# Two-layer graph neural network with neighbour aggregation over edge windows

A Trainium2 kernel in raw Bass, and a series of changes to it. Each change is traced through the code, then its result is given.

The kernel first sorts edges into windows: the vector engine packs a node code and a source index into one fp32 number per edge, shifts each window into place, and the tensor engine transposes the result. The flag `whole`, read at run time through `when`, chooses between phases that aggregate by these edge windows and a slower path in which `sum_over_edges` gathers, sums and scatters 125 edges at a time. Each phase walks G = 200 groups of 500 nodes. The sync engine loads and stores, the pool engine gathers rows into a ring of four buffers, and the vector, scalar and tensor engines normalise, multiply and split values into high and low parts. Counting semaphores order the engines inside a phase, and an `ExitStack` named `own` holds each section's buffers and semaphores.

## The inputs

The reference program's inputs, by name, type and shape:

~~~text
x: float32 [100000, 128]
src: int32 [50000]
dst: int32 [50000]
L0_gnn_w1: float32 [128, 256]
L0_gnn_b1: float32 [256]
L0_gnn_w2: float32 [256, 256]
L0_gnn_b2: float32 [256]
L0_gnn_w3: float32 [256, 256]
L0_gnn_b3: float32 [256]
L0_gnn_w4: float32 [256, 128]
L0_gnn_b4: float32 [128]
L1_gnn_W_self1: float32 [128, 256]
L1_gnn_W_neigh1: float32 [128, 256]
L1_gnn_b1: float32 [256]
L1_gnn_W_self2: float32 [256, 128]
L1_gnn_W_neigh2: float32 [256, 128]
L1_gnn_b2: float32 [128]
~~~

## The kernel

This version passes the check below. Parts that the changes do not touch are left out, as marked.

~~~python
from contextlib import ExitStack
import concourse.bass as bass
from concourse import mybir
from concourse.alu_op_type import AluOpType as ALU
F32 = mybir.dt.float32
F32R = mybir.dt.float32r
I32 = mybir.dt.int32
ACT = mybir.ActivationFunctionType
AX_X, AX_XY = mybir.AxisListType.X, mybir.AxisListType.XY
IN_F, HID = 128, 256
EPS = 1e-5
SUB = 125
PLACES = 4
GROUP = SUB * PLACES
COLS = 128
STATW = IN_F + 2
RING = 4
NOWHERE = 1 << 20
GPART = 100
HALVES = 2
SRC_BITS = 17
CODE0 = 84
# ... lines 23 to 27 left out
BY_EDGE = Windows(3, 42, 42)
BY_NODE = Windows(4, 31, 32)
def gnn_program(nc, x, src, dst, w1, b1, w2, b2, w3, b3, w4, b4, ws1, wn1, c1, ws2, wn2, c2, out):
    N, E = x.shape[0], src.shape[0]
    G = N // GROUP
    W = BY_EDGE.n
    T, TG = G * W, HALVES * W
    ER = E // SUB
    EPP = E // GPART
    RPP = EPP // SUB
    NOBODY = PLACES * BY_EDGE.step
    assert N == G * GROUP and G == HALVES * GPART and E == ER * SUB and EPP == RPP * SUB and G % (2 * RING) == 0
    PACK = 1 << SRC_BITS
    h1_rows = nc.dram_tensor("h1_rows", (N, HID), F32).ap()
    x1_rows = nc.dram_tensor("x1_rows", (N, STATW), F32).ap()
    z_rows = nc.dram_tensor("z_rows", (N, IN_F), F32).ap()
    part_rows = nc.dram_tensor("part_rows", (N, IN_F), F32).ap()
    sum_rows = nc.dram_tensor("sum_rows", (N, HID), F32).ap()
# ... lines 46 to 48 left out
    with ctx:
        def sb(name, shape, dt=F32, where=ctx):
            return where.enter_context(nc.sbuf_tensor(name, shape, dt))
        def sem(name, where=ctx):
            return where.enter_context(nc.semaphore(name))
# ... lines 54 to 65 left out
        W_IN = {"w1": w1, "ws1": ws1, "wn1": wn1}
        W_HID = {"w2": w2, "w3": w3, "w4": w4}
# ... lines 68 to 80 left out
        BW = at
        bias_r = sb("bias_r", [128, BW], F32R)
        rows = [sb(f"rows{q}", [128, PLACES, HID]) for q in range(RING)]
        idx_ring = [sb(f"idx_ring{q}", [128, PLACES], I32) for q in range(RING)]
        pick = [sb(f"pick{q}", [128, 512]) for q in range(RING)]
        banks = [ctx.enter_context(nc.psum_tensor(f"bank{i}", [128, 1024], F32)) for i in range(4)]
        def places(ps, b, used=SUB):
            return ps[:, 512 * b:512 * (b + 1)].rearrange("p (j c) -> p j c", c=COLS)[:, :, 0:used]
        with ExitStack() as own:
            st = lambda name, shape, dt=F32: sb(name, shape, dt, own)
            ss = lambda name: sem(name, own)
            bstage = st("bstage", [2, BW])
            bhi, blo = st("bhi", [2, BW], F32R), st("blo", [2, BW])
            dst_i = st("dst_i", [GPART, EPP], I32)
            edge_of = st("edge_of", [GPART, T], I32)
            edge_f = st("edge_f", [GPART, T])
            dst_f = st("dst_f", [GPART, RPP])
            below = st("below", [GPART, RPP, T])
            first_i, first = st("first_i", [GPART, TG], I32), st("first", [GPART, TG])
            nodes = st("nodes", [GPART, TG])
            row_f, row_i, row2_i = st("row_f", [GPART, TG]), st("row_i", [GPART, TG], I32), st("row2_i", [GPART, TG], I32)
            WIN = 252
            dwin, swin = st("dwin", [GPART, TG, WIN], I32), st("swin", [GPART, TG, WIN], I32)
            va, vb, vc = (st(n, [GPART, TG, WIN]) for n in ("va", "vb", "vc"))
            shift_f, shift_i = st("shift_f", [GPART, TG]), st("shift_i", [GPART, TG], I32)
            bit_i, bit, not_bit = st("bit_i", [GPART, TG], I32), st("bit", [GPART, TG]), st("not_bit", [GPART, TG])
            packed_i = st("packed_i", [GPART, TG, SUB], I32)
            slot_node = st("slot_node", [GPART, TG, SUB])
            rank, total, same = (st(n, [GPART, TG, SUB]) for n in ("rank", "total", "same"))
            tally, verdict, ones_sq = st("tally", [GPART, 2]), st("verdict", [128, 2]), st("ones_sq", [GPART, 128])
            pk_i = st("pk_i", [128, T], I32)
            nd_i, tmp_i, off_i, p0_i = (st(n, [128, T], I32) for n in ("nd_i", "tmp_i", "off_i", "p0_i"))
            ndf, bad, pf = (st(n, [128, T]) for n in ("ndf", "bad", "pf"))
            loaded = ss("su_loaded")
            wloaded = ss("su_wloaded")
# ... lines 116 to 131 left out
            def _(sp):
                sp.dma_start(dst_i[:], dst.rearrange("(p e) -> p e", p=GPART)).then_inc(loaded, 16)
                for n, w in {**W_IN, **W_HID}.items():
                    sp.dma_start(wf[n][:], w.rearrange("(k p) n -> p k n", p=128)).then_inc(wloaded, 16)
                for k, w in enumerate((ws2, wn2)):
                    sp.dma_start(wf["wo"][:, :, IN_F * k:IN_F * (k + 1)],
                                 w.rearrange("(k p) n -> p k n", p=128)).then_inc(wloaded, 16)
            @block.scalar
            def _(act):
                act.wait_ge(consts, 1)
                for n, b in (("b1", b1), ("b2", b2), ("b3", b3), ("b4", b4), ("c1", c1), ("c2", c2)):
                    lo = bias_at[n][0]
                    act.dma_start(bstage[:, lo:lo + b.shape[0]],
                                  b.rearrange("(o n) -> o n", o=1).broadcast_to([2, b.shape[0]])).then_inc(wloaded, 16)
                act.wait_ge(wloaded, 16 * (len(W_IN) + len(W_HID) + 2 + 6))
                for n in wf:
                    nc.scalar.activation(wh[n][:], wf[n][:], ACT.Copy)
                nc.scalar.activation(bhi[:], bstage[:], ACT.Copy).then_inc(hi_done, 1)
# ... lines 150 to 182 left out
            def _(pe):
                pe.wait_ge(cmp_done, 1)
                for g in range(TG):
                    for r in range(RPP):
                        last = nc.tensor.matmul(ps_cnt[0:GPART, g:g + 1], below[:, r, GPART * g:GPART * (g + 1)],
                                                iota_cols[0:GPART, 1:2], start=(r == 0), stop=(r == RPP - 1))
                last.then_inc(cnt_done, 1)
                pe.wait_ge(tallied, 1)
                nc.tensor.matmul(ps_cnt[:, 512:514], ones_sq[:], tally[:], start=True, stop=True).then_inc(summed, 1)
                pe.wait_ge(wins_ready, 1)
                for ps, win in ((ps_pk, va), (ps_w, total)):
                    for g in range(TG):
                        last = nc.tensor.transpose(ps[0:SUB, 128 * g:128 * g + GPART],
                                                   win[:, g, 0:SUB], ident[0:GPART, 0:GPART])
                last.then_inc(turned, 1)
            @block.vector
            def _(dve):
                count = [0]
                def then(ins):
                    count[0] += 1
                    ins.then_inc(dchain, 1)
                    dve.wait_ge(dchain, count[0])
                V = nc.vector
# ... lines 206 to 219 left out
                V.tensor_copy(row_i[:], row_f[:])
                V.tensor_scalar(row2_i[:], row_f[:], 1.0, None, ALU.add).then_inc(rows_ready, 1)
                dve.wait_ge(hi_done, 1)
                for n in wf:
# ... lines 224 to 226 left out
                V.scalar_tensor_tensor(out=bias_r[0:2, :], in0=blo[:], scalar=ident[0:2, 1:2], in1=bstage[:],
                                       op0=ALU.mult, op1=ALU.add)
                dve.wait_ge(win_in, 16 * 4 * TG)
                bc = lambda a, w: a.unsqueeze(2).broadcast_to([GPART, TG, w])
                then(V.tensor_tensor(va[:], dwin[:], bc(first[:], WIN), ALU.subtract))
# ... lines 232 to 235 left out
                then(V.tensor_tensor(vc[:], va[:], bc(nodes[:], WIN), ALU.is_lt))
                then(V.tensor_tensor(vb[:], vb[:], vc[:], ALU.mult))
                then(V.scalar_tensor_tensor(out=vc[:], in0=va[:], scalar=float(-NOBODY), in1=vb[:], op0=ALU.add, op1=ALU.mult))
                then(V.tensor_scalar(va[:], vc[:], float(NOBODY - CODE0), float(PACK), ALU.add, ALU.mult))
                then(V.tensor_tensor(vb[:], va[:], swin[:], ALU.add))
                a, b, width = vb, va, 252
                for k in (6, 5, 4, 3, 2, 1, 0):
                    width = SUB + (1 << k) - 1
                    then(V.tensor_scalar(bit_i[:], shift_i[:], k, 1, ALU.logical_shift_right, ALU.bitwise_and))
                    V.tensor_copy(bit[:], bit_i[:])
                    then(V.tensor_scalar(not_bit[:], bit_i[:], 1.0, None, ALU.is_lt))
                    V.tensor_tensor(vc[:, :, 0:width], a[:, :, 1 << k:(1 << k) + width], bc(bit[:], width), ALU.mult)
                    then(V.tensor_tensor(b[:, :, 0:width], a[:, :, 0:width], bc(not_bit[:], width), ALU.mult))
                    then(V.tensor_tensor(b[:, :, 0:width], vc[:, :, 0:width], b[:, :, 0:width], ALU.add))
                    a, b = b, a
                assert a is va
                then(V.tensor_copy(packed_i[:], va[:, :, 0:SUB]))
                then(V.tensor_scalar(packed_i[:], packed_i[:], SRC_BITS, None, ALU.arith_shift_right))
                then(V.tensor_scalar(slot_node[:], packed_i[:], float(CODE0), None, ALU.add))
                then(V.memset(rank[:], 1.0))
                sn = slot_node
                V.tensor_scalar(same[:], sn[:], float(NOBODY), None, ALU.is_lt)
                then(V.tensor_tensor(vb[:, :, 1:SUB], sn[:, :, 1:], sn[:, :, :SUB - 1], ALU.is_lt))
                V.tensor_reduce(tally[:, 0:1], same[:], AX_XY, ALU.add)
                V.tensor_reduce(tally[:, 1:2], vb[:, :, 1:SUB], AX_XY, ALU.add).then_inc(tallied, 1)
                dve.wait_ge(tallied, 1)
                for k in range(7):
                    s = 1 << k
                    then(V.tensor_tensor(same[:, :, s:], sn[:, :, s:], sn[:, :, :SUB - s], ALU.is_equal))
                    then(V.tensor_tensor(vb[:, :, s:SUB], same[:, :, s:], rank[:, :, :SUB - s], ALU.mult))
                    then(V.tensor_tensor(rank[:, :, s:], rank[:, :, s:], vb[:, :, s:SUB], ALU.add))
                for k in range(7):
                    s = 1 << k
                    then(V.tensor_tensor(same[:, :, s:], sn[:, :, s:], sn[:, :, :SUB - s], ALU.is_equal))
                    then(V.tensor_tensor(vb[:, :, s:SUB], same[:, :, s:], rank[:, :, s:], ALU.mult))
# ... lines 271 to 277 left out
                P = slice(0, SUB)
# ... lines 279 to 297 left out
        P = slice(0, SUB)
        V = nc.vector
        issued = sem("gathers_issued")
        def steps(eng, step, unroll=RING):
# ... lines 302 to 308 left out
            for k in range(ahead + n, G + 3):
                step(k, k)
        def product(out_ap, parts, first, last):
            done = None
            for n, (lh, ll, rh, rl) in enumerate(parts):
# ... lines 314 to 317 left out
        def feature_major(ps, w, xs, bias, blocks=2):
# ... lines 319 to 325 left out
            return done
        def node_major(out_of, width, wname, hi, lo, bias):
            b0 = bias_at[bias][0]
            for j in range(PLACES):
# ... lines 330 to 348 left out
        def window_of(win, pick_q, w):
            width = PLACES * win.span
            return pick_q[P, width * w:width * (w + 1)]
        def gathers(pool, bound, win, k, q, table, width, landed, copied):
            nc.gpsimd.tensor_copy(idx_ring[q][P, 0:win.n], idx_all[P, bass.ds(k * win.n, win.n)]).then_inc(copied, 1)
            wait(pool, copied, k + 1)
            pool.sem_inc(issued, 1)
            for w in range(win.n):
                nc.gpsimd.indirect_dma_start(
                    out=rows[q][P, w, 0:width], out_offset=None, in_=table,
                    in_offset=bass.IndirectOffsetOnAxis(ap=idx_ring[q][P, w:w + 1], axis=0),
                    bounds_check=bound, oob_is_err=False).then_inc(landed[q], 16)
        def when(eng, want):
            return eng.If(eng.value_load(whole[0:1, 0:1], min_val=0, max_val=1) == want)
        def used2(k, q, n):
            return (k - q) * (n // 2) + n
        def used4(k, q, n):
            return (k - q) * (n // RING) + n
        def phase1(win, table, width, edges):
            tag = f"p1{"ge"[edges]}_"
            with ExitStack() as own:
                st = lambda name, shape, dt=F32: sb(name, shape, dt, own)
                ss = lambda name: sem(name, own)
                xo = [st(f"{tag}x{q}", [128, PLACES, IN_F]) for q in range(RING)]
                hs = [st(f"{tag}h{q}", [128, PLACES, HID]) for q in range(2)]
                NS = PLACES + win.n
                stats = [st(f"{tag}stats{q}", [128, NS, 6]) for q in range(2)]
                msum, mdif, msq, var, dev, rstd, mean, nmr = (
                    [st(f"{tag}{n}{q}", [128, NS]) for q in range(2)]
                    for n in ("msum", "mdif", "msq", "var", "dev", "rstd", "mean", "nmr"))
                locs = [st(f"{tag}locs{q}", [128, PLACES]) for q in range(2)]
                x_in = [ss(f"{tag}x_in{q}") for q in range(RING)]
# ... lines 381 to 394 left out
                def _(sp):
                  with when(sp, edges):
                    def load(k, q):
                        sp.dma_start(xo[q][P], xg[k]).then_inc(x_in[q], 16)
                    def step(k, n):
                        q = (n - 3) % 2
                        if n + RING < G:
                            sp.wait_ge(s_T, k + 1)
                            load(k + RING, n % RING)
                        if n >= 3:
                            sp.wait_ge(s_hs, k - 2)
                            sp.dma_start(hg[k - 3], hs[q][P]).then_inc(h_out[q], 16)
                    sp.wait_ge(s_zero, 1)
                    for q in range(RING):
                        load(q, q)
                    steps(sp, step)
                    for q in range(2):
                        sp.wait_ge(h_out[q], 16 * (G // 2))
                @block.gpsimd
                def _(pool):
                  with when(pool, edges):
                    bound = pool.to_reg(N - 1)
                    def step(k, n):
                        if n + RING < G:
                            pool.wait_ge(s_T, k + 1)
                            gathers(pool, bound, win, k + RING, n % RING, table, width, r_in, copied)
                    for q in range(RING):
                        gathers(pool, bound, win, q, q, table, width, r_in, copied)
                    steps(pool, step)
                    for q in range(RING):
                        pool.wait_ge(r_in[q], 16 * win.n * (G // RING))
                @block.vector
                def _(dve):
                  with when(dve, edges):
                    CH = 4
                    def by(factor):
                        return (factor, ALU.is_equal, ALU.mult) if edges else (None, ALU.is_equal)
                    def prepare_a(k, q, r):
# ... lines 433 to 437 left out
                        for j in range(win.n):
                            last = V.bn_stats(stats[q][P, PLACES + j, :], rows[r][P, j, 0:IN_F])
                        last.then_inc(s_dve, 1)
                    def prepare_b(k, q, r):
                        s = stats[q]
                        dve.wait_ge(s_dve, k * CH + 1)
                        V.tensor_tensor(mdif[q][P], s[P, :, 1], s[P, :, 4], ALU.subtract)
                        V.tensor_tensor(msum[q][P], s[P, :, 1], s[P, :, 4], ALU.add)
                        V.tensor_tensor(var[q][P], s[P, :, 2], s[P, :, 5], ALU.add).then_inc(s_dve, 1)
                        dve.wait_ge(s_dve, k * CH + 2)
                        V.tensor_tensor(msq[q][P], mdif[q][P], mdif[q][P], ALU.mult)
                        V.tensor_scalar(mean[q][P], msum[q][P], 0.5, None, ALU.mult).then_inc(s_dve, 1)
                        dve.wait_ge(s_dve, k * CH + 3)
                        V.scalar_tensor_tensor(out=var[q][P], in0=msq[q][P], scalar=IN_F / 4.0, in1=var[q][P],
                                               op0=ALU.mult, op1=ALU.add).then_inc(s_var, 1)
                        for j in range(win.n if edges else 0):
                            V.tensor_scalar(rows[r][P, j, 0:IN_F], rows[r][P, j, 0:IN_F], mean[q][P, PLACES + j:PLACES + j + 1],
                                            0.0, ALU.subtract, ALU.max)
                    def prepare_c(k, q, r):
                        dve.wait_ge(s_dev, k + 1)
                        V.reciprocal(rstd[q][P], dev[q][P]).then_inc(s_dve, 1)
                        dve.wait_ge(s_dve, k * CH + 4)
                        V.scalar_tensor_tensor(out=nmr[q][P], in0=mean[q][P], scalar=-1.0, in1=rstd[q][P],
                                               op0=ALU.mult, op1=ALU.mult).then_inc(s_norm, 1)
# ... lines 462 to 465 left out
                    def step(k, n):
                        q = n % 2
                        if n < G:
                            dve.wait_ge(s_thi, k + 1)
                            wait(dve, s_A, k - 1)
                            V.tensor_tensor(tlo[q][:, 0, :].rearrange("p (j c) -> p j c", c=SUB), places(psT[q], 0),
                                            thi[q][:, 0, :].bitcast(F32).rearrange("p (j c) -> p j c", c=SUB),
                                            ALU.subtract).then_inc(s_tlo, 1)
                        if n + 2 < G:
                            prepare_a(k + 2, q, (n + 2) % RING)
                        if n + 2 < G:
                            prepare_b(k + 2, q, (n + 2) % RING)
                        if 1 <= n <= G:
                            dve.wait_ge(s_ahi, k)
                            wait(dve, s_H, k - 2)
                            V.scalar_tensor_tensor(out=alo[1 - q][:], in0=psA[:].rearrange("p (b c) -> p b c", c=512)[:, :, 0:GROUP],
                                                   scalar=0.0, in1=ahi[1 - q][:].bitcast(F32),
                                                   op0=ALU.max, op1=ALU.subtract).then_inc(s_alo, 1)
                        if n + 2 < G:
                            wait(dve, s_T, k - 1)
                            prepare_c(k + 2, q, (n + 2) % RING)
                    for q in range(RING):
                        last = V.memset(xo[q][96:128], 0.0)
                    last.then_inc(s_zero, 1)
                    for q in range(2):
                        prepare_a(q, q, q)
# ... lines 492 to 495 left out
                def _(act):
                  with when(act, edges):
                    A = nc.scalar.activation
                    def root(k, q):
                        act.wait_ge(s_var, k + 1)
                        A(dev[q][P], var[q][P], ACT.Sqrt, bias=eps_col[P, 0:1], scale=1.0 / IN_F).then_inc(s_dev, 1)
                    def normalise(k, q, r):
                        act.wait_ge(s_norm, k + 1)
# ... lines 504 to 530 left out
                def _(pe):
                  with when(pe, edges):
                    def step(k, n):
                        q = n % 2
                        if n < G:
                            pe.wait_ge(s_own, k + 1)
                            pe.wait_ge(s_prep, k + 1)
                            wait(pe, s_tlo, k - 1)
                            turn(psT[q], 0, lambda j: xo[n % RING][0:SUB + 1, j, :])
                            add_windows(win, psT[q], 0, rows[n % RING], pick[n % RING], 0, False).then_inc(s_T, 1)
                        if 1 <= n <= G:
                            pe.wait_ge(s_tlo, k)
                            wait(pe, s_alo, k - 1)
                            feature_major(psA, [("w1", 0)], [(thi[1 - q][:, 0, :], tlo[1 - q][:, 0, :])], "b1").then_inc(s_A, 1)
                        if 2 <= n <= G + 1:
                            pe.wait_ge(s_alo, k - 1)
                            wait(pe, s_hs, k - 2)
                            node_major(lambda j: psH[P, HID * j:HID * (j + 1)], HID, "w2", ahi[q], alo[q], "b2").then_inc(s_H, 1)
                    steps(pe, step)
        def phase2(win, table, width, edges):
            tag = f"p2{"ge"[edges]}_"
            with ExitStack() as own:
# ... lines 553 to 601 left out
                def _(pool):
                  with when(pool, edges):
                    bound = pool.to_reg(N - 1)
                    def step(k, n):
                        if n + RING < G:
                            pool.wait_ge(s_T, k + 1)
                            gathers(pool, bound, win, k + RING, n % RING, table, width, r_in, copied)
                    for q in range(RING):
                        gathers(pool, bound, win, q, q, table, width, r_in, copied)
                    steps(pool, step)
                    for q in range(RING):
                        pool.wait_ge(r_in[q], 16 * win.n * (G // RING))
                @block.vector
                def _(dve):
                  with when(dve, edges):
                    CH = 3
# ... lines 618 to 675 left out
                def _(act):
                  with when(act, edges):
                    A = nc.scalar.activation
# ... lines 679 to 730 left out
        def phase3(win, table, width, edges):
            tag = f"p3{"ge"[edges]}_"
            with ExitStack() as own:
                st = lambda name, shape, dt=F32: sb(name, shape, dt, own)
                ss = lambda name: sem(name, own)
                XR = 2 * RING
# ... lines 737 to 757 left out
                def _(sp):
                  with when(sp, edges):
                    def step(k, n):
                        q = n % 2
                        if n >= 3:
                            sp.wait_ge(s_os, k - 2)
                            if n + 5 < G:
                                sp.dma_start(xo[(n - 3) % XR][P], x1g[k + 5]).then_inc(x_in[(n - 3) % XR], 16)
                            sp.dma_start(pg[k - 3], os[1 - q][P]).then_inc(o_out[1 - q], 16)
                            sp.wait_ge(s_zs, k - 2)
                            sp.dma_start(zg[k - 3], zs[1 - q][P]).then_inc(z_out[1 - q], 16)
                    for q in range(XR):
                        sp.dma_start(xo[q][P], x1g[q]).then_inc(x_in[q], 16)
                    steps(sp, step, XR)
                    for q in range(2):
                        sp.wait_ge(o_out[q], 16 * (G // 2))
                        sp.wait_ge(z_out[q], 16 * (G // 2))
                @block.gpsimd
                def _(pool):
                  with when(pool, edges):
                    bound = pool.to_reg(N - 1)
                    def step(k, n):
                        if n + RING < G:
                            pool.wait_ge(s_T, k + 1)
                            gathers(pool, bound, win, k + RING, n % RING, table, width, r_in, copied)
                    for q in range(RING):
                        gathers(pool, bound, win, q, q, table, width, r_in, copied)
                    steps(pool, step, XR)
                    for q in range(RING):
                        pool.wait_ge(r_in[q], 16 * win.n * (G // RING))
                @block.vector
                def _(dve):
                  with when(dve, edges):
# ... lines 791 to 810 left out
                    def step(k, n):
# ... lines 812 to 817 left out
                        if n < G:
                            dve.wait_ge(s_thi, k + 1)
                            wait(dve, s_A, k - 1)
                            V.scalar_tensor_tensor(out=tlo[q][:].rearrange("p b (j c) -> p (b j) c", c=SUB),
                                                   in0=psT[q][:].rearrange("p (j c) -> p j c", c=COLS)[:, :, 0:SUB], scalar=0.0,
                                                   in1=thi[q][:].bitcast(F32).rearrange("p b (j c) -> p (b j) c", c=SUB),
                                                   op0=ALU.max, op1=ALU.subtract).then_inc(s_tlo, 1)
                        if n + 2 < G:
                            wait(dve, s_T, k - 1)
                            prepare(k + 2, q, (n + 2) % RING, (n + 2) % XR)
                        if 1 <= n <= G:
                            dve.wait_ge(s_ahi, k)
                            wait(dve, s_H, k - 2)
                            V.scalar_tensor_tensor(out=alo[1 - q][:], in0=psA[:].rearrange("p (b c) -> p b c", c=512)[:, :, 0:GROUP],
                                                   scalar=0.0, in1=ahi[1 - q][:].bitcast(F32),
                                                   op0=ALU.max, op1=ALU.subtract).then_inc(s_alo, 1)
                    for q in range(RING):
                        last = V.memset(hn[q][96:128], 0.0)
                    last.then_inc(s_dve, 1)
                    dve.wait_ge(s_dve, 1)
                    for q in range(2):
                        prepare(q, q, q, q)
                    steps(dve, step, XR)
                @block.scalar
                def _(act):
                  with when(act, edges):
                    A = nc.scalar.activation
# ... lines 845 to 862 left out
                def _(pe):
                  with when(pe, edges):
                    def step(k, n):
# ... lines 866 to 876 left out
                        if 2 <= n <= G + 1:
                            pe.wait_ge(s_alo, k - 1)
                            wait(pe, s_os, k - 2)
                            node_major(lambda j: psH[P, HID * j:HID * (j + 1)], HID, "wo", ahi[q], alo[q], "c2").then_inc(s_H, 1)
                    steps(pe, step, XR)
        def phase4(win, table, width, edges):
            tag = f"p4{"ge"[edges]}_"
            with ExitStack() as own:
# ... lines 885 to 901 left out
                def _(sp):
                  with when(sp, edges):
                    def step(k, n):
                        q = n % 2
                        if 1 <= n <= G:
                            sp.wait_ge(s_os, k)
                            sp.dma_start(og[k - 1], os[1 - q][P]).then_inc(o_out[1 - q], 16)
                            if n + 1 < G:
                                sp.dma_start(po[1 - q][P], pg[k + 1]).then_inc(p_in[1 - q], 16)
                    for q in range(2):
                        sp.dma_start(po[q][P], pg[q]).then_inc(p_in[q], 16)
                    steps(sp, step)
                    for q in range(2):
                        sp.wait_ge(o_out[q], 16 * (G // 2))
                @block.gpsimd
                def _(pool):
                  with when(pool, edges):
                    bound = pool.to_reg(N - 1)
                    def step(k, n):
                        if n + RING < G:
                            pool.wait_ge(s_T, k + 1)
                            gathers(pool, bound, win, k + RING, n % RING, table, width, r_in, copied)
                    for q in range(RING):
                        gathers(pool, bound, win, q, q, table, width, r_in, copied)
                    steps(pool, step)
                    for q in range(RING):
                        pool.wait_ge(r_in[q], 16 * win.n * (G // RING))
                @block.vector
                def _(dve):
                  with when(dve, edges):
# ... lines 932 to 939 left out
                    def step(k, n):
# ... lines 941 to 944 left out
                        if 1 <= n <= G:
# ... lines 946 to 949 left out
                            V.tensor_tensor(os[1 - q][P], psH[1 - q][P, 0:512].rearrange("p (j f) -> p j f", f=IN_F),
                                            po[1 - q][P], ALU.add).then_inc(s_os, 1)
                    for q in range(2):
                        prepare(q, q, q)
                    steps(dve, step)
                @block.scalar
                def _(act):
                  with when(act, edges):
                    def step(k, n):
                        q = n % 2
                        if n < G:
                            act.wait_ge(s_T, k + 1)
                            wait(act, s_H, k - 1)
                            nc.scalar.activation(zt[q][:, :, 0:SUB], places(psT[q], 0), ACT.Copy).then_inc(s_zt, 1)
                    steps(act, step)
                @block.tensor
                def _(pe):
                  with when(pe, edges):
                    def step(k, n):
                        q = n % 2
                        if n < G:
                            pe.wait_ge(r_in[n % RING], used4(k, n % RING, 16 * win.n))
                            pe.wait_ge(s_prep, k + 1)
                            wait(pe, s_zt, k - 1)
                            add_windows(win, psT[q], 0, rows[n % RING], pick[n % RING], 0, True).then_inc(s_T, 1)
                        if 1 <= n <= G:
                            pe.wait_ge(s_zt, k)
                            wait(pe, s_os, k - 2)
                            for j in range(PLACES):
                                done = nc.tensor.matmul(psH[1 - q][P, IN_F * j:IN_F * (j + 1)], zt[1 - q][:, j, 0:SUB], ident[:],
                                                        start=True, stop=True, is_transpose=True)
                            done.then_inc(s_H, 1)
                    steps(pe, step)
        def sum_over_edges(name, table, width, kind):
            with ExitStack() as own:
                st = lambda n, shape, dt=F32: sb(f"{name}_{n}", shape, dt, own)
                ss = lambda n: sem(f"{name}_{n}", own)
                zeros = st("zeros", [128, PLACES * HID])
                src_col, dst_col, put_col = (st(n, [128, 1], I32) for n in ("src_col", "dst_col", "put_col"))
                dst_row = st("dst_row", [128, SUB], I32)
                dst_f, again = st("dst_f", [128, 1]), st("again", [128, 1])
                same, earlier, both = st("same", [128, SUB]), st("earlier", [128, SUB]), st("both", [128, SUB])
                got, sums = st("got", [128, HID]), st("sums", [128, HID])
                stat, mv, dev, rstd = st("stat", [128, 6]), st("mv", [128, 2]), st("dev", [128, 1]), st("rstd", [128, 1])
                s_zero, cleared, e_in, r_in, sent = ss("zero"), ss("cleared"), ss("e_in"), ss("r_in"), ss("sent")
                s_var, s_dev, s_ready, s_prod, s_sums, s_dve = (
                    ss(n) for n in ("var", "dev", "ready", "prod", "sums", "dve"))
                ps = banks[0]
                block = own.enter_context(nc.Block())
                @block.sync
                def _(sp):
                    with when(sp, 0):
                        sp.wait_ge(s_zero, 1)
                        with sp.Fori(0, G, 1) as g:
                            sp.dma_start(sum_rows.rearrange("(g p j) f -> g p (j f)", p=SUB, j=PLACES)[g],
                                         zeros[P]).then_inc(cleared, 16)
                            sp.wait_ge(cleared, g * 16 + 16)
                        def load(c):
                            for col, edge in ((src_col, src), (dst_col, dst)):
                                sp.dma_start(col[P], edge.rearrange("(c p o) -> c p o", p=SUB, o=1)[c]).then_inc(e_in, 16)
                            sp.dma_start(dst_row[P], dst.rearrange("(c o e) -> c o e", o=1, e=SUB)[c]
                                         .broadcast_to([SUB, SUB])).then_inc(e_in, 16)
                        load(0)
                        with sp.Fori(1, ER, 1) as c:
                            sp.wait_ge(sent, c * 16)
                            sp.sem_inc(issued, 1)
                            load(c)
                @block.gpsimd
                def _(pool):
                    with when(pool, 0):
                        nc.gpsimd.memset(zeros[:], 0.0).then_inc(s_zero, 1)
                        nc.gpsimd.memset(got[:], 0.0).then_inc(s_zero, 1)
                        nc.gpsimd.memset(earlier[:], 1.0).then_inc(s_zero, 1)
                        pool.wait_ge(s_zero, 3)
                        nc.gpsimd.affine_select(out=earlier[:], in_=earlier[:], compare_op=ALU.is_gt, fill=0.0, base=0,
                                                pattern=[[-1, SUB]], channel_multiplier=1).then_inc(s_zero, 1)
                        bound = pool.to_reg(N - 1)
                        pool.wait_ge(cleared, 16 * G)
                        with pool.Fori(0, ER, 1) as c:
                            pool.wait_ge(e_in, c * 48 + 48)
                            pool.sem_inc(issued, 1)
                            for to, frm, col, w in ((got, table, src_col, width), (sums, sum_rows, dst_col, HID)):
                                nc.gpsimd.indirect_dma_start(
                                    out=to[P, 0:w], out_offset=None, in_=frm,
                                    in_offset=bass.IndirectOffsetOnAxis(ap=col[P, 0:1], axis=0),
                                    bounds_check=bound, oob_is_err=False).then_inc(r_in, 16)
                            pool.wait_ge(s_sums, c + 1)
                            pool.sem_inc(issued, 1)
                            nc.gpsimd.indirect_dma_start(
                                out=sum_rows, out_offset=bass.IndirectOffsetOnAxis(ap=put_col[P, 0:1], axis=0),
                                in_=sums[P, 0:HID], in_offset=None, bounds_check=bound, oob_is_err=False).then_inc(sent, 16)
                            pool.wait_ge(sent, c * 16 + 16)
                            pool.sem_inc(issued, 1)
                @block.vector
                def _(dve):
                    with when(dve, 0):
                        dve.wait_ge(s_zero, 4)
                        with dve.Fori(0, ER, 1) as c:
                            count = [0]
                            per = {"normalise": 7, "normalised": 5, "as_is": 4}[kind]
                            def then(ins):
                                count[0] += 1
                                assert count[0] <= per
                                ins.then_inc(s_dve, 1)
                                dve.wait_ge(s_dve, c * per + count[0])
                            dve.wait_ge(e_in, c * 48 + 48)
                            then(V.tensor_copy(dst_f[P], dst_col[P]))
                            then(V.tensor_scalar(same[P], dst_row[P], dst_f[P, 0:1], None, ALU.is_equal))
                            then(V.tensor_tensor(both[P], same[P], earlier[P], ALU.mult))
                            then(V.tensor_reduce(again[P], both[P], AX_X, ALU.max))
                            dve.wait_ge(r_in, c * 32 + 32)
                            last = V.scalar_tensor_tensor(out=put_col[P], in0=again[P], scalar=float(NOWHERE), in1=dst_f[P],
                                                          op0=ALU.mult, op1=ALU.add)
                            if kind == "normalise":
                                then(V.bn_stats(stat[P], got[P, 0:IN_F]))
                                V.memset(got[P, IN_F:IN_F + 1], 1.0)
                                V.bn_aggr(mv[P], stat[P]).then_inc(s_var, 1)
                                dve.wait_ge(s_dev, c + 1)
                                then(V.reciprocal(rstd[P], dev[P]))
                                then(V.tensor_scalar(got[P, 0:IN_F], got[P, 0:IN_F], mv[P, 0:1], rstd[P, 0:1], ALU.subtract, ALU.mult))
                                V.tensor_scalar(got[P, 0:IN_F], got[P, 0:IN_F], 0.0, None, ALU.max).then_inc(s_ready, 1)
                            elif kind == "normalised":
                                then(V.tensor_scalar(got[P, 0:IN_F], got[P, 0:IN_F], got[P, IN_F:IN_F + 1],
                                                     got[P, IN_F + 1:IN_F + 2], ALU.subtract, ALU.mult))
                                V.tensor_scalar(got[P, 0:IN_F], got[P, 0:IN_F], 0.0, None, ALU.max).then_inc(s_ready, 1)
                            else:
                                last.then_inc(s_ready, 1)
                            dve.wait_ge(s_prod, c + 1)
                            V.tensor_tensor(sums[P], sums[P], ps[P, 0:HID], ALU.add).then_inc(s_sums, 1)
                @block.scalar
                def _(act):
                    if kind == "normalise":
                        with when(act, 0):
                            with act.Fori(0, ER, 1) as c:
                                act.wait_ge(s_var, c + 1)
                                nc.scalar.activation(dev[P], mv[P, 1:2], ACT.Sqrt, bias=eps_col[P, 0:1]).then_inc(s_dev, 1)
                @block.tensor
                def _(pe):
                    with when(pe, 0):
                        with pe.Fori(0, ER, 1) as c:
                            pe.wait_ge(s_ready, c + 1)
                            nc.tensor.matmul(ps[P, 0:HID], same[P, 0:SUB], got[P], start=True, stop=True).then_inc(s_prod, 1)
        def windows_by_node():
            win = BY_NODE
            T4 = G * win.n
            with ExitStack() as own:
                part_i, place_i, p0 = (sb(f"bn_{n}", [128, T4], I32, own) for n in ("part", "place", "p0"))
                first, ready = sem("bn_first", own), sem("bn_ready", own)
                block = own.enter_context(nc.Block())
                @block.gpsimd
                def _(pool):
                    with when(pool, 0):
                        nc.gpsimd.iota(idx_all[:], [[SUB, T4]], base=0, channel_multiplier=1)
                        nc.gpsimd.iota(part_i[:], [[0, G], [SUB, win.n]], base=0, channel_multiplier=1)
                        nc.gpsimd.iota(p0[:], [[0, G], [win.step, win.n]], base=0, channel_multiplier=0).then_inc(first, 1)
                @block.vector
                def _(dve):
                    with when(dve, 0):
                        dve.wait_ge(first, 1)
                        V.tensor_scalar(place_i[:], part_i[:], 3, None, ALU.bitwise_and).then_inc(ready, 1)
                        dve.wait_ge(ready, 1)
                        V.tensor_scalar(part_i[:], part_i[:], 2, None, ALU.logical_shift_right).then_inc(ready, 1)
                        dve.wait_ge(ready, 2)
                        V.tensor_tensor(part_i[:], part_i[:], p0[:], ALU.subtract).then_inc(ready, 1)
                        dve.wait_ge(ready, 3)
                        V.scalar_tensor_tensor(out=loc_all[:], in0=place_i[:], scalar=float(win.span), in1=part_i[:],
                                               op0=ALU.mult, op1=ALU.add)
        def degrees_by_node():
            with ExitStack() as own:
                deg = sb("dn_deg", [128, G * BY_NODE.n], F32, own)
                landed, ready = sem("dn_landed", own), sem("dn_ready", own)
                block = own.enter_context(nc.Block())
                @block.sync
                def _(sp):
                    with when(sp, 0):
                        with nc.allow_non_contiguous_dma("one column of a table"):
                            sp.dma_start(deg[P].unsqueeze(2), sum_rows.rearrange("(t p) f -> p t f", p=SUB)[:, :, IN_F:IN_F + 1]
                                         ).then_inc(landed, 16)
                        sp.wait_ge(landed, 16)
                @block.vector
                def _(dve):
                    with when(dve, 0):
                        dve.wait_ge(landed, 16)
                        V.tensor_scalar(deg[P], deg[P], 1.0, None, ALU.max).then_inc(ready, 1)
                        dve.wait_ge(ready, 1)
                        V.reciprocal(wgt_all[P], deg[P])
        phase1(BY_EDGE, x, IN_F, 1)
# ... lines 1137 to 1149 left out
_INS = ["x", "src", "dst", "L0_gnn_w1", "L0_gnn_b1", "L0_gnn_w2", "L0_gnn_b2", "L0_gnn_w3", "L0_gnn_b3",
        "L0_gnn_w4", "L0_gnn_b4", "L1_gnn_W_self1", "L1_gnn_W_neigh1", "L1_gnn_b1", "L1_gnn_W_self2",
        "L1_gnn_W_neigh2", "L1_gnn_b2"]
def kernel(**inputs):
# ... lines 1154 to 1159 left out
    for name in _INS:
        a = _np.ascontiguousarray(inputs[name])
        arrays[f"in_{name}_dram"] = a
        args.append(nc.dram_tensor(f"in_{name}_dram", a.shape, _mybir.dt.from_np(a.dtype), kind="ExternalInput").ap())
    shape = inputs["x"].shape
    args.append(nc.dram_tensor("out_0_dram", shape, _mybir.dt.float32, kind="ExternalOutput").ap())
# ... lines 1166 to 1169 left out
~~~

## The check

Each version is built for the chip and then run in the instruction-level simulator with its race detector on. The run must end, and the outputs must be finite and agree with the reference within bounds. A version can fail by a data race (a PSUM bank conflict among them), a semaphore race, a deadlock, NaN or inf, wrong values, a read of memory that it has not written, or a refusal by the build. The simulator fills memory that was never written with NaN and refuses most reads of bytes that still belong to an earlier tile.

## Change 1, to the kernel above

~~~diff
--- before.py
+++ after.py
@@ -103,7 +103,7 @@
             dwin, swin = st("dwin", [GPART, TG, WIN], I32), st("swin", [GPART, TG, WIN], I32)
             va, vb, vc = (st(n, [GPART, TG, WIN]) for n in ("va", "vb", "vc"))
             shift_f, shift_i = st("shift_f", [GPART, TG]), st("shift_i", [GPART, TG], I32)
-            bit_i, bit, not_bit = st("bit_i", [GPART, TG], I32), st("bit", [GPART, TG]), st("not_bit", [GPART, TG])
+            bit_i, bit = st("bit_i", [GPART, TG], I32), st("bit", [GPART, TG])
             packed_i = st("packed_i", [GPART, TG, SUB], I32)
             slot_node = st("slot_node", [GPART, TG, SUB])
             rank, total, same = (st(n, [GPART, TG, SUB]) for n in ("rank", "total", "same"))
@@ -242,11 +242,10 @@
                 for k in (6, 5, 4, 3, 2, 1, 0):
                     width = SUB + (1 << k) - 1
                     then(V.tensor_scalar(bit_i[:], shift_i[:], k, 1, ALU.logical_shift_right, ALU.bitwise_and))
-                    V.tensor_copy(bit[:], bit_i[:])
-                    then(V.tensor_scalar(not_bit[:], bit_i[:], 1.0, None, ALU.is_lt))
-                    V.tensor_tensor(vc[:, :, 0:width], a[:, :, 1 << k:(1 << k) + width], bc(bit[:], width), ALU.mult)
-                    then(V.tensor_tensor(b[:, :, 0:width], a[:, :, 0:width], bc(not_bit[:], width), ALU.mult))
-                    then(V.tensor_tensor(b[:, :, 0:width], vc[:, :, 0:width], b[:, :, 0:width], ALU.add))
+                    then(V.tensor_copy(bit[:], bit_i[:]))
+                    then(V.tensor_tensor(vc[:, :, 0:width], a[:, :, 1 << k:(1 << k) + width], a[:, :, 0:width], ALU.subtract))
+                    then(V.tensor_tensor(vc[:, :, 0:width], vc[:, :, 0:width], bc(bit[:], width), ALU.mult))
+                    then(V.tensor_tensor(b[:, :, 0:width], vc[:, :, 0:width], a[:, :, 0:width], ALU.add))
                     a, b = b, a
                 assert a is va
                 then(V.tensor_copy(packed_i[:], va[:, :, 0:SUB]))
@@ -992,8 +991,8 @@
                 got, sums = st("got", [128, HID]), st("sums", [128, HID])
                 stat, mv, dev, rstd = st("stat", [128, 6]), st("mv", [128, 2]), st("dev", [128, 1]), st("rstd", [128, 1])
                 s_zero, cleared, e_in, r_in, sent = ss("zero"), ss("cleared"), ss("e_in"), ss("r_in"), ss("sent")
-                s_var, s_dev, s_ready, s_prod, s_sums, s_dve = (
-                    ss(n) for n in ("var", "dev", "ready", "prod", "sums", "dve"))
+                s_mask, s_var, s_dev, s_ready, s_prod, s_sums, s_dve = (
+                    ss(n) for n in ("mask", "var", "dev", "ready", "prod", "sums", "dve"))
                 ps = banks[0]
                 block = own.enter_context(nc.Block())
                 @block.sync
@@ -1012,15 +1011,13 @@
                         load(0)
                         with sp.Fori(1, ER, 1) as c:
                             sp.wait_ge(sent, c * 16)
-                            sp.sem_inc(issued, 1)
                             load(c)
                 @block.gpsimd
                 def _(pool):
                     with when(pool, 0):
                         nc.gpsimd.memset(zeros[:], 0.0).then_inc(s_zero, 1)
-                        nc.gpsimd.memset(got[:], 0.0).then_inc(s_zero, 1)
                         nc.gpsimd.memset(earlier[:], 1.0).then_inc(s_zero, 1)
-                        pool.wait_ge(s_zero, 3)
+                        pool.wait_ge(s_zero, 2)
                         nc.gpsimd.affine_select(out=earlier[:], in_=earlier[:], compare_op=ALU.is_gt, fill=0.0, base=0,
                                                 pattern=[[-1, SUB]], channel_multiplier=1).then_inc(s_zero, 1)
                         bound = pool.to_reg(N - 1)
@@ -1043,7 +1040,9 @@
                 @block.vector
                 def _(dve):
                     with when(dve, 0):
-                        dve.wait_ge(s_zero, 4)
+                        dve.wait_ge(s_zero, 3)
+                        V.memset(got[:], 0.0).then_inc(s_mask, 1)
+                        dve.wait_ge(s_mask, 1)
                         with dve.Fori(0, ER, 1) as c:
                             count = [0]
                             per = {"normalise": 7, "normalised": 5, "as_is": 4}[kind]
@@ -1062,11 +1061,11 @@
                                                           op0=ALU.mult, op1=ALU.add)
                             if kind == "normalise":
                                 then(V.bn_stats(stat[P], got[P, 0:IN_F]))
-                                V.memset(got[P, IN_F:IN_F + 1], 1.0)
                                 V.bn_aggr(mv[P], stat[P]).then_inc(s_var, 1)
                                 dve.wait_ge(s_dev, c + 1)
                                 then(V.reciprocal(rstd[P], dev[P]))
                                 then(V.tensor_scalar(got[P, 0:IN_F], got[P, 0:IN_F], mv[P, 0:1], rstd[P, 0:1], ALU.subtract, ALU.mult))
+                                V.memset(got[P, IN_F:IN_F + 1], 1.0)
                                 V.tensor_scalar(got[P, 0:IN_F], got[P, 0:IN_F], 0.0, None, ALU.max).then_inc(s_ready, 1)
                             elif kind == "normalised":
                                 then(V.tensor_scalar(got[P, 0:IN_F], got[P, 0:IN_F], got[P, IN_F:IN_F + 1],
~~~

The change selects shifted values through a difference in `vc` scaled by `bit`, dropping `not_bit`; in `sum_over_edges` it moves the `got` memset to the vector engine, moves the column memset, and drops one `issued` increment. Two things are to be checked: whether the differences in `vc` stay exact in fp32, and whether the full memset of `got` finishes before the first gather writes it.

`then(V.tensor_scalar(va[:], vc[:], float(NOBODY - CODE0), float(PACK), ALU.add, ALU.mult))` turns a masked entry, whose `vc` is 0, into 84 * 131072 = 11010048, and an entry of node 0, whose `vc` is -168, into -11010048. `swin` then adds the source. Each value stays under 2^24 = 16777216, but the two lie about 22020096 apart. The Trainium skill's VectorE page gives fp32 arithmetic, exact for integers only below 2^24; above it fp32 holds only even ones.

Take a masked entry with source 10 in front of a node-0 entry with source 5, and a set `bit`. The difference -22020101 becomes -22020100, and adding 11010058 back gives -11010042, which is source 6. The node code survives, so a neighbouring row is gathered for that edge.

`V.memset(got[:], 0.0)` now increments `s_mask`, while the pool's first gather waits on `cleared` and `e_in`. Nothing orders the two, a second fault. It lies under `when(dve, 0)` and is met only where `whole` reads 0; the rounding sits in the unconditional setup and feeds the edge phases wrong sources.

Verdict: it gives wrong values.

Result: the version gave wrong values.

~~~text
output 0 (100000, 128): relative error 1.595e-01 (under 2e-2 is asked for); farthest at (69184, 91): -0.04116189479827881 for -4.313286781311035
~~~

## Change 2, to the kernel above

~~~diff
--- before.py
+++ after.py
@@ -103,7 +103,7 @@
             dwin, swin = st("dwin", [GPART, TG, WIN], I32), st("swin", [GPART, TG, WIN], I32)
             va, vb, vc = (st(n, [GPART, TG, WIN]) for n in ("va", "vb", "vc"))
             shift_f, shift_i = st("shift_f", [GPART, TG]), st("shift_i", [GPART, TG], I32)
-            bit_i, bit, not_bit = st("bit_i", [GPART, TG], I32), st("bit", [GPART, TG]), st("not_bit", [GPART, TG])
+            bit_i, bit = st("bit_i", [GPART, TG], I32), st("bit", [GPART, TG])
             packed_i = st("packed_i", [GPART, TG, SUB], I32)
             slot_node = st("slot_node", [GPART, TG, SUB])
             rank, total, same = (st(n, [GPART, TG, SUB]) for n in ("rank", "total", "same"))
@@ -242,11 +242,10 @@
                 for k in (6, 5, 4, 3, 2, 1, 0):
                     width = SUB + (1 << k) - 1
                     then(V.tensor_scalar(bit_i[:], shift_i[:], k, 1, ALU.logical_shift_right, ALU.bitwise_and))
-                    V.tensor_copy(bit[:], bit_i[:])
-                    then(V.tensor_scalar(not_bit[:], bit_i[:], 1.0, None, ALU.is_lt))
-                    V.tensor_tensor(vc[:, :, 0:width], a[:, :, 1 << k:(1 << k) + width], bc(bit[:], width), ALU.mult)
-                    then(V.tensor_tensor(b[:, :, 0:width], a[:, :, 0:width], bc(not_bit[:], width), ALU.mult))
-                    then(V.tensor_tensor(b[:, :, 0:width], vc[:, :, 0:width], b[:, :, 0:width], ALU.add))
+                    then(V.tensor_copy(bit[:], bit_i[:]))
+                    then(V.tensor_tensor(vc[:, :, 0:width], a[:, :, 1 << k:(1 << k) + width], a[:, :, 0:width], ALU.subtract))
+                    then(V.tensor_tensor(vc[:, :, 0:width], vc[:, :, 0:width], bc(bit[:], width), ALU.mult))
+                    then(V.tensor_tensor(b[:, :, 0:width], vc[:, :, 0:width], a[:, :, 0:width], ALU.add))
                     a, b = b, a
                 assert a is va
                 then(V.tensor_copy(packed_i[:], va[:, :, 0:SUB]))
@@ -258,7 +257,6 @@
                 then(V.tensor_tensor(vb[:, :, 1:SUB], sn[:, :, 1:], sn[:, :, :SUB - 1], ALU.is_lt))
                 V.tensor_reduce(tally[:, 0:1], same[:], AX_XY, ALU.add)
                 V.tensor_reduce(tally[:, 1:2], vb[:, :, 1:SUB], AX_XY, ALU.add).then_inc(tallied, 1)
-                dve.wait_ge(tallied, 1)
                 for k in range(7):
                     s = 1 << k
                     then(V.tensor_tensor(same[:, :, s:], sn[:, :, s:], sn[:, :, :SUB - s], ALU.is_equal))
@@ -992,8 +990,8 @@
                 got, sums = st("got", [128, HID]), st("sums", [128, HID])
                 stat, mv, dev, rstd = st("stat", [128, 6]), st("mv", [128, 2]), st("dev", [128, 1]), st("rstd", [128, 1])
                 s_zero, cleared, e_in, r_in, sent = ss("zero"), ss("cleared"), ss("e_in"), ss("r_in"), ss("sent")
-                s_var, s_dev, s_ready, s_prod, s_sums, s_dve = (
-                    ss(n) for n in ("var", "dev", "ready", "prod", "sums", "dve"))
+                s_mask, s_var, s_dev, s_ready, s_prod, s_sums, s_dve = (
+                    ss(n) for n in ("mask", "var", "dev", "ready", "prod", "sums", "dve"))
                 ps = banks[0]
                 block = own.enter_context(nc.Block())
                 @block.sync
@@ -1012,15 +1010,13 @@
                         load(0)
                         with sp.Fori(1, ER, 1) as c:
                             sp.wait_ge(sent, c * 16)
-                            sp.sem_inc(issued, 1)
                             load(c)
                 @block.gpsimd
                 def _(pool):
                     with when(pool, 0):
                         nc.gpsimd.memset(zeros[:], 0.0).then_inc(s_zero, 1)
-                        nc.gpsimd.memset(got[:], 0.0).then_inc(s_zero, 1)
                         nc.gpsimd.memset(earlier[:], 1.0).then_inc(s_zero, 1)
-                        pool.wait_ge(s_zero, 3)
+                        pool.wait_ge(s_zero, 2)
                         nc.gpsimd.affine_select(out=earlier[:], in_=earlier[:], compare_op=ALU.is_gt, fill=0.0, base=0,
                                                 pattern=[[-1, SUB]], channel_multiplier=1).then_inc(s_zero, 1)
                         bound = pool.to_reg(N - 1)
@@ -1043,7 +1039,9 @@
                 @block.vector
                 def _(dve):
                     with when(dve, 0):
-                        dve.wait_ge(s_zero, 4)
+                        dve.wait_ge(s_zero, 3)
+                        V.memset(got[:], 0.0).then_inc(s_mask, 1)
+                        dve.wait_ge(s_mask, 1)
                         with dve.Fori(0, ER, 1) as c:
                             count = [0]
                             per = {"normalise": 7, "normalised": 5, "as_is": 4}[kind]
@@ -1062,11 +1060,11 @@
                                                           op0=ALU.mult, op1=ALU.add)
                             if kind == "normalise":
                                 then(V.bn_stats(stat[P], got[P, 0:IN_F]))
-                                V.memset(got[P, IN_F:IN_F + 1], 1.0)
                                 V.bn_aggr(mv[P], stat[P]).then_inc(s_var, 1)
                                 dve.wait_ge(s_dev, c + 1)
                                 then(V.reciprocal(rstd[P], dev[P]))
                                 then(V.tensor_scalar(got[P, 0:IN_F], got[P, 0:IN_F], mv[P, 0:1], rstd[P, 0:1], ALU.subtract, ALU.mult))
+                                V.memset(got[P, IN_F:IN_F + 1], 1.0)
                                 V.tensor_scalar(got[P, 0:IN_F], got[P, 0:IN_F], 0.0, None, ALU.max).then_inc(s_ready, 1)
                             elif kind == "normalised":
                                 then(V.tensor_scalar(got[P, 0:IN_F], got[P, 0:IN_F], got[P, IN_F:IN_F + 1],
~~~

The change selects shifted values through a difference in `vc`, drops `not_bit` and the vector wait on `tallied`, moves the `got` memsets, and drops one `issued` increment. Two things are to be checked: whether `same` and `vb` are rewritten only after the reductions into `tally` have read them, and whether the differences in `vc` stay exact in fp32.

`V.tensor_reduce(tally[:, 0:1], same[:], AX_XY, ALU.add)` reads `same` and increments nothing. The next reduction reads `vb` and increments `tallied`, on which the vector engine no longer waits. The loop's first instruction, at s = 1, writes `same[:, :, s:]`; its `then` waits only after issuing it. The last vector wait before that write covers the `is_lt` into `vb`, ahead of both reductions. `vb` is rewritten one instruction later, behind that `then`, but no wait orders the write of `same` behind its reader, which is a data race. The Trainium skill's VectorE page found one intervening instruction enough even against a stale read, so with the second reduction between them it is the simulator's rule that is broken here.

The differences in `vc` are a second fault. A masked entry is 84 * 131072 and a node-0 entry -84 * 131072, so they differ by about 22020096, over 2^24; odd differences round and sources shift by one. That shows only in the finished outputs, whereas the race is met in the setup.

Verdict: it fails with a data race.

Result: the version failed with a data race.

~~~text
RaceCondition: Single-core race (core 0)
WRITE(same) without proper synchronization with prior op READ(same) which is DVE instruction #76, but this WRITE is only synchronized with DVE instructions through #75.
Prior Instruction I-357 : DVE TensorReduce wait:S[su_dve]>=53 out=[dt.float32@tally_set:[[2, 100], [1, 1]]] in=[dt.float32@same_set:[[750, 100], [125, 6], [1, 125]]] op=AluOpType.add axis=AxisListType.XY 
Current Instruction I-359 : DVE TensorTensor out=[dt.float32@same_set+1:[[750, 100], [125, 6], [1, 124]]] in=[dt.float32@slot_node_set+1:[[750, 100], [125, 6], [1, 124]], dt.float32@slot_node_set:[[750, 100], [125, 6], [1, 124]]] op=AluOpType.is_equal  update:S[su_dve]++1
~~~

## Change 3, to the kernel above

~~~diff
--- before.py
+++ after.py
@@ -1004,6 +1004,7 @@
                             sp.dma_start(sum_rows.rearrange("(g p j) f -> g p (j f)", p=SUB, j=PLACES)[g],
                                          zeros[P]).then_inc(cleared, 16)
                             sp.wait_ge(cleared, g * 16 + 16)
+                            sp.sem_inc(issued, 1)
                         def load(c):
                             for col, edge in ((src_col, src), (dst_col, dst)):
                                 sp.dma_start(col[P], edge.rearrange("(c p o) -> c p o", p=SUB, o=1)[c]).then_inc(e_in, 16)
@@ -1089,6 +1090,12 @@
                         with pe.Fori(0, ER, 1) as c:
                             pe.wait_ge(s_ready, c + 1)
                             nc.tensor.matmul(ps[P, 0:HID], same[P, 0:SUB], got[P], start=True, stop=True).then_inc(s_prod, 1)
+            with nc.Block() as block:
+                @block.gpsimd
+                def _(pool):
+                    with when(pool, 0):
+                        for s in (s_zero, cleared, e_in, s_var, s_dev, s_ready, s_prod, s_sums, s_dve):
+                            pool.sem_clear(s)
         def windows_by_node():
             win = BY_NODE
             T4 = G * win.n
~~~

The change adds an `issued` increment to the clearing loop of `sum_over_edges` and appends a block in which the pool engine clears nine of that function's semaphores. Two things are to be checked: whether every increment of and wait on those nine semaphores is finished before `sem_clear` runs, and whether the handles are still safe to clear once `own` has closed.

In its last trip the pool waits for `e_in` at 48 * ER and `s_sums` at ER. The last load comes after the sync engine's whole clearing loop, so its waits on `s_zero` and `cleared` are over; its remaining waits are on `sent`, which is not cleared. The increment of `s_sums` is the vector engine's last instruction. It follows that engine's waits on `s_zero`, `e_in`, `s_dve`, `s_dev` and `s_prod`. `s_prod` at ER needs the tensor engine past `s_ready`, and `s_dev` at ER needs the scalar engine past `s_var`. So all nine counts and their waits are over before the pool leaves its loop and reaches `pool.sem_clear(s)`.

After `own` closes, the Python names still denote the same semaphores, and `sum_over_edges` requests none before opening the new Block. A later section opens its Block after this one closes. The kernel already rests on that boundary: `degrees_by_node` reads `sum_rows` from the sync engine with no wait on the pool's last `sent`. The clear therefore leaves zero, the value from which a later holder counts.

Verdict: it passes the check.

Result: the version passed the check.
